# A change to a kernel

A Trainium2 kernel in raw Bass. Each change is traced through the code before it is run; then its result is given, and at the end why.

## The inputs

The reference program's inputs, by name, type and shape:

~~~text
x: float32 [128, 64, 128]
ctx_1024: float32 [128, 64, 128]
mask_BxS2_ff1: float32 [128, 64]
mask_BxS2_bk0: bool [128, 64]
g_xattn: float32 [4]
g_ffn: float32 [4]
L0_xattn_Wq: float32 [1024, 128]
L0_xattn_Wk: float32 [256, 128]
L0_xattn_Wv: float32 [256, 128]
L0_xattn_Wo: float32 [128, 1024]
L0_ffn_W_qkv: float32 [128, 384]
L0_ffn_b_qkv: float32 [384]
L0_ffn_W_gate: float32 [128, 8]
L0_ffn_b_gate: float32 [8]
L0_ffn_W_experts: float32 [8, 128, 128]
L0_ffn_b_experts: float32 [8, 128]
L1_xattn_Wq: float32 [128, 128]
L1_xattn_bq: float32 [128]
L1_xattn_Wk: float32 [128, 128]
L1_xattn_bk: float32 [128]
L1_xattn_Wv: float32 [128, 128]
L1_xattn_bv: float32 [128]
L1_xattn_Wo: float32 [128, 128]
L1_xattn_bo: float32 [128]
L1_ffn_sg: float32 [352, 128]
L1_ffn_su: float32 [352, 128]
L1_ffn_sd: float32 [128, 352]
L1_ffn_rg: float32 [7, 352, 128]
L1_ffn_ru: float32 [7, 352, 128]
L1_ffn_rd: float32 [7, 128, 352]
L1_ffn_wr: float32 [7, 128]
L1_ffn_rb: float32 [7]
L2_xattn_rms_scale: float32 [128]
L2_xattn_q_w: float32 [4, 128, 32]
L2_xattn_kv_w: float32 [2, 1, 128, 32]
L2_xattn_out_w: float32 [4, 32, 128]
L2_ffn_Wr: float32 [128, 8]
L2_ffn_br: float32 [8]
L2_ffn_W1: float32 [8, 128, 512]
L2_ffn_W2: float32 [8, 512, 128]
L3_xattn_Wq: float32 [128, 1024]
L3_xattn_Wk: float32 [128, 1024]
L3_xattn_Wv: float32 [128, 1024]
L3_xattn_Wo: float32 [1024, 128]
L3_ffn_W_r: float32 [128, 128]
L3_ffn_W_k: float32 [128, 128]
L3_ffn_W_v: float32 [128, 128]
L3_ffn_mu_r: float32 [128]
L3_ffn_mu_k: float32 [128]
~~~

## The kernel

This version passes the check below. Parts that the changes do not touch are left out, as marked.

~~~python
import itertools
from contextlib import ExitStack
import concourse.bass as bass
from concourse import mybir
ALU = mybir.AluOpType
ACT = mybir.ActivationFunctionType
F32 = mybir.dt.float32
F32R = mybir.dt.float32r
U8 = mybir.dt.uint8
U32 = mybir.dt.uint32
BF16 = mybir.dt.bfloat16
AX_X = mybir.AxisListType.X
P = 128
B, S, D = 128, 64, 128
NT = B * S // P
GT = 256
TPG = GT // P
BPG = GT // S
NG = B * S // GT
# ... lines 20 to 62 left out
TILES2 = B * S // GT + E_FF2 - 1
# ... lines 64 to 69 left out
class Layer:
    def __init__(self, n, name, order, uses, body_banks, heads=0, scale=1.0, cross=False,
# ... lines 72 to 78 left out
        for item, lag in order:
            if item[0] in ("L", "M", "H", "S", "P", "N"):
# ... lines 81 to 89 left out
        kind = name.rstrip("0123456789.")
# ... lines 91 to 93 left out
def make_layers():
    attention = {"T": 2, "A": 2}
    narrow = {"T": 2, "A": 1}
    l0x = Layer(0, "l0x", stages(
        "L++ T0- S0 T1- S1 P0 F+ A0- M++ Q0+ N0 K0+ A1- N1 Q1+ P1 Q2+ W0- Q3+ W1- V0+"),
        attention, (6, 7), 16, 64 ** -0.5, True)
    l0f = Layer(1, "l0f", stages(
        "T1- S0 F+ T0- QK+ L++ G+ S1 A0- P0 H+ P1 E0.0+ E0.1+ A1- C+ V0+ N0 N1 Z0+ E1.0+ E1.1+ M++ Z1+"),
        narrow, (6, 7), 16, 8 ** -0.5, False, E_FF0, 2)
    l1x = Layer(2, "l1x", stages(
        "F+ S0 QK+ S1 L++ T0- T1- N0 A0- A1- P0 P1 N1 M++ V+ X0- X1- W0- W1-"),
        narrow, (6, 7), 16, 8 ** -0.5, True)
    l1f = Layer(3, "l1f", [], {}, (0, 1, 2, 3), experts=E_FF1, top=2)
    l2x = Layer(4, "l2x", stages(
        "S0 L++ F+ S1 Q+ T0- T1- P0 A0- P1 A1- K+ N0 M++ X0- X1- N1 W0- V+ W1-"),
# ... lines 109 to 115 stand in the diff
class Group:
    def __init__(self, layer, pair, par):
        self.layer, self.pair, self.par = layer, pair, par
    def ahead(self, n):
        k = self.par + n
# ... lines 121 to 128 left out
        self.sem, self.per, self.base, n = sem, per, {}, self.credit
        for layer in layers:
# ... lines 131 to 133 left out
    def after(self, g, k):
        per = self.per[g.layer.name]
        return g.pair * (2 * per) + (self.base[g.layer.n] + g.par * per + k + 1)
class DmaStep:
# ... lines 138 to 140 left out
        for layer in layers:
            self.base[layer.n] = n
            n += per.get(layer.name, 0) * PAIRS
    def sem(self, g):
        return self.sems[g.par]
    def all(self, g):
        per = self.per[g.layer.name]
        return g.pair * per + (self.base[g.layer.n] + per)
# ... lines 149 to 153 left out
    def bank(self, g, u):
        return self.slots[(g.par * self.uses + u) % len(self.slots)]
# ... lines 156 to 159 left out
def build(nc, x_in, ctx_in, ctxT_in, mask1_in, mask2_in, small_in, late_in, w1_in, w2_in, out):
    layers = make_layers()
    L0X, L0F, L1X, L1F, L2X, L2F, L3X, L3F = layers
    base = {b: CREDIT for b in range(8)}
    bank_base = []
    for layer in layers:
        bank_base.append(dict(base))
        layer.front_ring = Ring((4, 5), len(layer.front), dict(base))
        layer.body_ring = Ring(layer.body_banks, len(layer.body), dict(base))
# ... lines 169 to 176 left out
    ctx = ExitStack()
    with ctx:
        def sb(name, shape, dt=F32):
            return ctx.enter_context(nc.sbuf_tensor(name, shape, dt))
        def step(name, **per):
            return Step(ctx.enter_context(nc.semaphore(name)), layers, per)
        def dma_step(name, **per):
            return DmaStep([ctx.enter_context(nc.semaphore(f"{name}{i}")) for i in range(2)], layers, per)
        ps = ctx.enter_context(nc.psum_tensor("ps", [P, 8, 512], F32))
# ... lines 186 to 191 left out
        xcT = sb("xcT", [P, 2, 2 * GT])
        qT = sb("qT", [P, 2, 8, GT])
        xhi = sb("xhi", [P, 2, GT])
        xlo = sb("xlo", [P, 2, GT])
# ... lines 196 to 220 left out
        with ExitStack() as shared:
            def sb_shared(name, shape):
                return shared.enter_context(nc.sbuf_tensor(name, shape, F32))
            arena_b = sb_shared("arena_b", [P, 8192])
            arena_a = sb_shared("arena_a", [P, 8192])
            probs = sb_shared("probs", [P, 2, TPG, 16 * S])
            pT = sb_shared("pT", [P, TPG, 8, P])
            oT = sb_shared("oT", [P, TPG, 8, P])
        with ExitStack() as shared:
            sb_shared("under_b", [P, 8192])
            parts = sb_shared("parts", [P, 8 * EXPERT1_UP])
            ring = sb_shared("ring", [P, 16384 - 8 * EXPERT1_UP])
# ... lines 233 to 238 stand in the diff
        parts_b = sb("parts_b", [P, 8192])
        xg, yg = xn, ctx_sb
        place = meta[:, 0:NT].bitcast(U32)
        back_to = meta[:, NT:2 * NT].bitcast(U32)
        weight = meta[:, 2 * NT:3 * NT]
# ... lines 244 to 270 left out
        table = sb("table", [1, 2, TILES2], U32)
# ... lines 272 to 277 left out
        scr_y = nc.dram_tensor("scr_y", (GT * TILES2, D), F32, kind="Internal")
        def w(name):
            a, b = SMALL_AT[name]
            return small[:, a:b]
        filled = [ctx.enter_context(nc.semaphore(f"filled{b}")) for b in range(8)]
        drained = [ctx.enter_context(nc.semaphore(f"drained{b}")) for b in range(8)]
        att = dict(l0x=2, l0f=2, l1x=2, l2x=2, l3x=2)
        all2 = dict(att, l3f=2)
        s_stats = step("s_stats", **dict(all2, l2x=4))
        s_aggr = step("s_aggr", **{k: 7 for k in all2})
        s_veps = step("s_veps", **dict({k: 1 for k in all2}, l2x=3))
        s_rstd = step("s_rstd", **{k: 1 for k in all2})
        s_xn = step("s_xn", **dict(all2, l2x=4))
# ... lines 291 to 296 stand in the diff
        s_exp = step("s_exp", l0x=2, l1x=2, l2x=2, l3x=2)
        s_sum = step("s_sum", l0x=2, l3x=2)
        s_rv = step("s_rv", **att)
        s_probs = step("s_probs", l0x=2, l0f=2, l3x=2)
        s_route = step("s_route", l0f=9)
        s_rexp = step("s_rexp", l0f=1)
        s_acc = step("s_acc", l0f=12)
        s_mix = step("s_mix", l3f=6)
        s_relu = step("s_relu", l3f=1)
        s_upd = step("s_upd", l0f=2, l1x=2, l3f=1)
        s_rank = step("s_rank", l0f=1)
        s_res = step("s_res", l2x=4, l3x=2)
        def sem(name):
            return ctx.enter_context(nc.semaphore(name))
# ... lines 311 to 320 left out
        m_down, m_out = sem("m_down"), sem("m_out")
# ... lines 322 to 333 left out
        s_small = ctx.enter_context(nc.semaphore("s_small"))
        s_bv = ctx.enter_context(nc.semaphore("s_bv"))
        s_ones = ctx.enter_context(nc.semaphore("s_ones"))
        s_swap = ctx.enter_context(nc.semaphore("s_swap"))
        s_rest = ctx.enter_context(nc.semaphore("s_rest"))
        s_x0 = ctx.enter_context(nc.semaphore("s_x0"))
        s_x = ctx.enter_context(nc.semaphore("s_x"))
        s_m1 = ctx.enter_context(nc.semaphore("s_m1"))
        s_m2 = ctx.enter_context(nc.semaphore("s_m2"))
        s_w1 = ctx.enter_context(nc.semaphore("s_w1"))
        s_hi = ctx.enter_context(nc.semaphore("s_hi"))
        s_lo = ctx.enter_context(nc.semaphore("s_lo"))
        s_late = ctx.enter_context(nc.semaphore("s_late"))
        s_w2 = ctx.enter_context(nc.semaphore("s_w2"))
        s_const = ctx.enter_context(nc.semaphore("s_const"))
        s_zero = ctx.enter_context(nc.semaphore("s_zero"))
        s_tanh = ctx.enter_context(nc.semaphore("s_tanh"))
        s_mask = ctx.enter_context(nc.semaphore("s_mask"))
        s_onemu = ctx.enter_context(nc.semaphore("s_onemu"))
        s_scale = ctx.enter_context(nc.semaphore("s_scale"))
# ... lines 354 to 360 stand in the diff
            return arena_b[:, par * 4096:par * 4096 + 2048].rearrange("p (c b k) -> p c b k", b=BPG, k=S)
        def v_heads(layer, par):
            nc2 = 2 if layer is L0X else 8
            arena = arena_a[:, par * 4096:par * 4096 + BPG * nc2 * S]
            return arena.rearrange("p (b c k) -> p b c k", b=BPG, k=S)
# ... lines 366 to 376 left out
        def as_r(ap):
            return ap.bitcast(F32R)
# ... lines 379 to 382 left out
                a = (e - 1) % 8 * EXPERT1_UP
                return parts[:, a:a + UP1]
            return parts_b[:, 2 * e * UP2:(2 * e + 1) * UP2]
        def up_lo(layer, e):
            if layer is L1F:
# ... lines 388 to 393 stand in the diff
        xT_ring = [qT[:, 0, 4:8, :].rearrange("p c t -> p (c t)"), qT[:, 1, 4:8, :].rearrange("p c t -> p (c t)"),
                   xcT[:, :, :].rearrange("p a t -> p (a t)")]
        xg1 = xcT[:, :, :].rearrange("p a t -> p (a t)").rearrange("p (k t d) -> p k t d", k=XG1, d=D)
        xn_all = arena_b[:, :].rearrange("p (n d) -> p n d", d=D)
        def up_pair(e):
# ... lines 399 to 403 left out
        def bank(b, n=512):
            return ps[:, b, 0:n]
# ... lines 406 to 438 left out
        block = ctx.enter_context(nc.Block())
        @block.sync
        def _(sp):
# ... lines 442 to 445 left out
            for s in (s_ctx, s_kspread):
# ... lines 447 to 478 left out
            def do(layer, item, g):
                if item == ("L", 0) and layer.cross:
                    if layer is L2X:
                        sp.wait_ge(s_xn.sem, s_xn.after(g.back(2), 3))
                        sp.dma_start(ctx_sb[:, g.par, :, :],
                                     ctx_v[:, bass.ds(g.tile(0), TPG), :]).then_inc(s_ctx.sem(g), 16)
                    else:
# ... lines 486 to 488 left out
                        sp.dma_start(xcT[:, g.par, GT:2 * GT],
                                     ctxT_in[:, bass.ds(g.tile(0) * P, GT)]).then_inc(s_ctx.sem(g), 16)
# ... lines 491 to 495 left out
                if item == ("VF", 0):
                    sp.wait_ge(s_upd.sem, s_upd.after(g, 0))
# ... lines 498 to 510 left out
            def store_tile(i):
                sp.wait_ge(m_out, i + 1)
# ... lines 513 to 583 left out
        def _(pool):
# ... lines 585 to 596 left out
            def start(layer):
# ... lines 598 to 609 left out
                if layer is L3X:
                    pool.wait_ge(m_out, TILES2)
                    pool.wait_ge(m_back, 1)
                    for i in range(2):
                        pool.wait_ge(m_y[i], 16 * ((TILES2 + 1 - i) // 2))
                    gather(0)
            def gather(n):
                g = Group(L3X, n // 2, n % 2)
                if n >= 2:
                    pool.wait_ge(s_res.sem, s_res.after(g.back(2), 1))
                for t in range(TPG):
                    tile = n * TPG + t
                    pool.indirect_dma_start(
                        out=yg[:, g.par, t, :], out_offset=None, in_=scr_y[:, :],
                        in_offset=bass.IndirectOffsetOnAxis(ap=back_to[:, tile:tile + 1], axis=0),
                        bounds_check=GT * TILES2 - 1, oob_is_err=False).then_inc(m_got[n % 2], 16)
            def gather_pair(n):
                g = Group(L2X, n // 2, n % 2)
                if n >= 2:
                    pool.wait_ge(s_res.sem, s_res.after(g.back(2), 3))
# ... lines 630 to 686 left out
            def do(layer, item, g):
                if item == ("L", 0):
# ... lines 689 to 694 left out
                    if layer is L3X and g.tile(0) // TPG + 1 < NG:
# ... lines 696 to 698 left out
                if item == ("G", 0):
                    n = TPG * layer.experts
                    pool.wait_ge(s_route.sem, s_route.after(g, 1))
                    pool.tensor_tensor(route[:, 1, 0:n], e_base[:, 0:n], route[:, 0, 0:n],
                                       ALU.pow).then_inc(s_rexp.sem, 1)
                if item[0] == "N" and layer in (L0X, L0F, L3X):
                    t, nh = item[1], layer.heads
                    pool.wait_ge(s_rv.sem, s_rv.after(g, t))
                    pr = probs[:, g.par, t, 0:nh * S].rearrange("p (h k) -> p h k", k=S)
                    pool.tensor_tensor(pr, pr, rv[:, t, 0:nh].unsqueeze(2).to_broadcast([P, nh, S]),
                                       ALU.mult).then_inc(s_probs.sem, 1)
            traverse(pool, do, start, top2, dispatch, unrolled=(L2X, L3X))
        @block.tensor
        def _(pe):
# ... lines 713 to 718 left out
            def last_uses(layer, kinds):
                return [v for v, item in enumerate(layer.front) if item[0] in kinds][-2:]
            def mm(o, lhsT, rhs, start=True, stop=True):
                return nc.tensor.matmul(o, lhsT, rhs, start=start, stop=stop, skip_group_check=True)
            def start(layer):
# ... lines 724 to 730 left out
                    pe.wait_ge(s_w1, 16)
                if layer is L2F:
                    for b in range(8):
                        pe.wait_ge(drained[b], bank_base[5][b])
                    pe.wait_ge(s_w2, 16)
# ... lines 736 to 742 stand in the diff
                kind, j = item[0:2]
                xT = xcT[:, g.par, 0:GT]
                cT = xcT[:, g.par, GT:2 * GT]
                if u == 1:
                    wait_drained(ring, g, 0)
                if kind == "E":
                    i = item[2]
                    b = take(ring, g, u)
                    mm(bank(b), xT[:, j * P:(j + 1) * P],
# ... lines 752 to 755 left out
                if kind == "F":
# ... lines 757 to 762 left out
                            last = nc.tensor.transpose(o[:, GT + t * P:GT + (t + 1) * P], ctxn[:, g.par, t, :], ident)
                    last.then_inc(filled[b], 1)
                    return
                if layer.cross and layer is not L2X and kind in ("QK", "K", "V"):
                    pe.wait_ge(s_ctx.sem(g), s_ctx.all(g))
# ... lines 768 to 778 stand in the diff
                        last = mm(o[:, i * GT:(i + 1) * GT], ww[:, i * P:(i + 1) * P], xT if kind == "Q" else cT)
                elif kind == "QK":
                    mm(o[:, 0:GT], w(layer.name + "_wq"), xT)
                    last = mm(o[:, GT:2 * GT], w(layer.name + "_wk"), cT if layer.cross else xT)
# ... lines 783 to 788 stand in the diff
                        for half in range(2):
                            ww = wv if layer is L2X else wv[:, half * n:(half + 1) * n]
                            last = mm(o[half * S:(half + 1) * S, i * n:(i + 1) * n],
                                      src[:, q * S:(q + 1) * S], ww)
                elif kind == "G":
                    ne = layer.experts
                    for t in range(TPG):
                        last = mm(o[:, t * ne:(t + 1) * ne], xT[:, t * P:(t + 1) * P], w(layer.name + "_wg"))
                elif kind == "C":
                    pe.wait_ge(s_route.sem, s_route.after(g, 8))
                    for t in range(TPG):
                        last = nc.tensor.transpose(o[0:8, t * P:(t + 1) * P], comb[:, g.par, t, :], ident)
                elif kind == "Z":
                    wait_drained(ring, g, layer.use(("C", 0)))
                    last = mm(o[:, 0:D], combT[0:8, g.par, j * P:(j + 1) * P], w("l0f_be")[0:8, :])
                last.then_inc(filled[b], 1)
            def heads_times_values(layer, g, t, u, ut):
# ... lines 806 to 811 left out
                for c, half, hb in itertools.product(range(n), range(2), range(2)):
# ... lines 813 to 815 left out
                    last = mm(bank(banks[half])[to, c * w0:(c + 1) * w0],
# ... lines 817 to 820 left out
            def do(layer, item, g):
                ring, fr = layer.body_ring, layer.front_ring
                kind = item[0]
                if kind in ("L", "M", "H", "P", "N"):
# ... lines 825 to 829 left out
                xT = xcT[:, g.par, 0:GT]
                if kind == "S":
# ... lines 832 to 834 left out
                    if t == 0:
                        for v in last_uses(layer, ("Q", "K", "QK")):
                            wait_drained(fr, g, v)
                        if layer in (L0F, L1X):
                            pe.wait_ge(s_kspread.sem(g), s_kspread.all(g))
# ... lines 840 to 863 left out
                elif kind == "T":
                    t = item[1]
                    if layer in (L0X, L0F, L3X):
                        pe.wait_ge(s_probs.sem, s_probs.after(g, t))
                    else:
                        pe.wait_ge(s_exp.sem, s_exp.after(g, t))
# ... lines 870 to 877 left out
                elif kind == "A":
                    t = item[1]
                    ut = layer.use(("T", t))
                    if t == 0:
                        for v in last_uses(layer, ("V",)):
                            wait_drained(fr, g, v)
# ... lines 884 to 929 left out
                elif kind == "KF":
                    pe.wait_ge(s_mix.sem, s_mix.after(g, 5))
                    b = take(ring, g, u)
                    mm(bank(b)[:, 0:GT], w("l3f_wk"), qT[:, g.par, 1, :]).then_inc(filled[b], 1)
# ... lines 934 to 938 left out
                elif kind == "VF":
                    pe.wait_ge(s_relu.sem, s_relu.after(g, 0))
# ... lines 941 to 971 left out
            def up_unit(u, weights):
                pe.wait_ge(n_xlo, u + 1)
                for c in range(3):
# ... lines 975 to 977 left out
                    for i in range(2):
                        a = r0 + i * I_FF
                        hi, lo = (as_r(weights[:, b + a:b + a + n]) for b in (0, UP1))
# ... lines 981 to 1004 left out
            def top2():
                pe.wait_ge(s_lo, 1)
                shared = parts[:, 7 * EXPERT1_UP:8 * EXPERT1_UP]
# ... lines 1008 to 1065 left out
            def up(i):
                pe.wait_ge(m_xlo, i + 1)
                pe.wait_ge(m_w[i % 4], 16 * (i // 4 + 1))
                for j in range(2):
                    if i >= 2:
                        pe.wait_ge(m_act, 2 * (i - 2) + j + 1)
                    for k in range(2):
                        a = (2 * j + k) * P
                        hi, lo = (as_r(wbuf[:, i % 4, a + n:a + n + P]) for n in (0, FFN2))
# ... lines 1075 to 1077 left out
                        last = mm(o, lo, as_r(xhi[:, i % 2, :]), start=False)
                    last.then_inc(m_up, 1)
            def down(i, e):
                pe.wait_ge(m_act, 2 * i + 2)
                if i >= 2:
                    pe.wait_ge(m_out, i - 1)
                for t in range(TPG):
                    for c in range(4):
                        last = mm(bank(4 + i % 2)[:, t * D:(t + 1) * D], qT[:, i % 2, c, t * P:(t + 1) * P],
                                  w2_sb[:, bass.ds(e + (FFN2 + c * D), D)], start=c == 0, stop=c == 3)
                last.then_inc(m_down, 1)
            def experts():
# ... lines 1090 to 1096 left out
                for i in range(TILES2):
                    if i + 1 < TILES2:
# ... lines 1099 to 1104 left out
                e = pe.value_load(table[0:1, 1, TILES2 - 1:TILES2], min_val=0, max_val=EXPERT2 * (E_FF2 - 1))
                down(TILES2 - 1, e)
            traverse(pe, do, start, top2, experts)
        @block.scalar
        def _(act):
            def wait_filled(ring, g, u):
                b = ring.bank(g, u)
                act.wait_ge(filled[b], ring.count(g, u))
                return b
            def wait_drained(ring, g, u):
                act.wait_ge(drained[ring.bank(g, u)], ring.count(g, u))
            def start(layer):
# ... lines 1117 to 1120 left out
                if layer is L1X:
# ... lines 1122 to 1125 left out
                    for b in L0F.body_banks:
                        act.wait_ge(drained[b], bank_base[2][b])
                    nc.scalar.dma_start(small[:, LATE_AT:LATE_AT + 1024 * len(LATE)], late_in).then_inc(s_late, 16)
                if layer is L2X:
                    act.wait_ge(n_out, UNIT0 + TILES1)
# ... lines 1131 to 1136 stand in the diff
                if layer in (L1F, L2F):
                    for b in layers[layer.n - 1].body_banks:
                        act.wait_ge(drained[b], bank_base[layer.n][b])
                    if layer is L1F:
                        act.wait_ge(s_w1, 16)
                    else:
                        act.wait_ge(s_w2, 16)
                    for e in range(8):
                        nc.scalar.activation(as_r(up_hi(layer, e)), up_full(layer, e), ACT.Copy).then_inc(s_hi, 1)
            def do(layer, item, g):
                ring, fr = layer.body_ring, layer.front_ring
                kind = item[0]
                if kind in ("L", "M", "H", "N", "S"):
                    return
                u = layer.use(item) if kind != "P" else None
                if kind == "F":
                    b = wait_filled(fr, g, u)
# ... lines 1154 to 1159 stand in the diff
                    b = wait_filled(fr, g, u)
                    j = item[1]
                    nc.scalar.activation(qT[:, g.par, 2 * j:2 * j + 2, :].rearrange("p c t -> p (c t)"), bank(b),
                                         ACT.Copy).then_inc(drained[b], 1)
                elif kind == "QK":
                    b = wait_filled(fr, g, u)
                    act.wait_ge(s_kspread.sem(g.back(2)), s_kspread.all(g.back(2)))
# ... lines 1167 to 1170 left out
                elif kind == "V" and layer in (L0X, L3X):
                    b = wait_filled(fr, g, u)
                    j = item[1]
                    o = arena_a[:, g.par * 4096 + j * 512:g.par * 4096 + (j + 1) * 512]
                    last = nc.scalar.activation(o, bank(b), ACT.Copy)
                    last.then_inc(drained[b], 1)
                elif kind == "V" and layer is L1X:
                    b = wait_filled(fr, g, u)
                    for half in range(2):
                        rows = slice(half * S, (half + 1) * S)
                        last = nc.scalar.activation(v_small(g.par)[rows, :, :, half * 8:(half + 1) * 8],
                                                    bank(b)[rows, 0:BPG * 64].rearrange("p (q c d) -> p q c d", c=8, d=8),
                                                    ACT.Copy)
                    last.then_inc(drained[b], 1)
                elif kind == "V" and layer is L2X:
                    b = wait_filled(fr, g, u)
                    for half in range(2):
                        rows = slice(half * S, (half + 1) * S)
                        last = nc.scalar.activation(v_rope(g.par)[rows, :, half * 32:(half + 1) * 32],
                                                    bank(b)[rows, 0:BPG * 32].rearrange("p (q d) -> p q d", d=32),
                                                    ACT.Copy)
                    last.then_inc(drained[b], 1)
                elif kind == "C":
                    b = wait_filled(fr, g, u)
                    nc.scalar.activation(combT[:, g.par, :], bank(b, GT)[0:8, :], ACT.Copy).then_inc(drained[b], 1)
                elif kind == "P" and layer is L0F:
                    t = item[1]
                    act.wait_ge(s_sub.sem, s_sub.after(g, t))
                    act.wait_ge(s_rv.sem, s_rv.after(g.back(1), t))
# ... lines 1200 to 1206 left out
                elif kind == "P":
# ... lines 1208 to 1213 left out
                    nc.scalar.activation(pr, pr, ACT.Exp, scale=layer.scale).then_inc(s_exp.sem, 1)
                elif kind == "T":
                    t = item[1]
                    for j in range(layer.uses["T"]):
                        b = wait_filled(ring, g, u + j)
                        n = min(4, layer.heads * S // P)
                        nc.scalar.activation(pT[:, t, 4 * j:4 * j + n, :].rearrange("p c t -> p (c t)"),
                                             bank(b, n * P), ACT.Copy).then_inc(drained[b], 1)
# ... lines 1222 to 1230 left out
                elif kind == "X":
# ... lines 1232 to 1236 left out
                    else:
                        nc.scalar.activation(oT[:, t, 0, :], bank(b, P), ACT.Copy).then_inc(drained[b], 1)
                elif kind == "RF":
                    b = wait_filled(ring, g, u)
                    act.wait_ge(s_upd.sem, s_upd.after(g.back(2), 0))
                    nc.scalar.activation(acc[:, g.par, :, :].rearrange("p t d -> p (t d)"), bank(b, GT),
                                         ACT.Sigmoid).then_inc(drained[b], 1)
            def turned(i):
# ... lines 1245 to 1247 left out
                nc.scalar.activation(as_r(xhi[:, i % 2, :]), bank(6 + i % 2, GT), ACT.Copy).then_inc(m_xhi, 1)
            def experts():
                for c in range(NCHUNK):
                    if c >= 2:
                        act.wait_ge(m_logit, c - 1)
                    for q in range(2):
                        act.wait_ge(m_xt, 2 * c + q + 1)
                        nc.scalar.activation(xT_chunk[:, c % 2, q * 512:(q + 1) * 512], bank(4 + q),
                                             ACT.Copy).then_inc(m_xtev, 1)
# ... lines 1257 to 1273 left out
            def split(u, src):
                if u >= 2:
                    act.wait_ge(n_up, 3 * (u - 2) + 3)
                nc.scalar.activation(as_r(xhi[:, u % 2, :]), src, ACT.Copy).then_inc(n_xhi, 1)
# ... lines 1278 to 1283 left out
            def top2():
                for c in range(NCHUNK + 2):
                    if c < NCHUNK:
# ... lines 1287 to 1289 left out
                        for q in range(2):
                            act.wait_ge(n_xt, 2 * c + q + 1)
                            nc.scalar.activation(xT_ring[c % 3][:, q * 512:(q + 1) * 512], bank(4 + q),
                                                 ACT.Copy).then_inc(n_xtev, 1)
# ... lines 1294 to 1307 left out
        def _(dve):
            def wait_filled(ring, g, u):
                b = ring.bank(g, u)
                dve.wait_ge(filled[b], ring.count(g, u))
                return b
            def xt(g, t):
                return x_sb[:, bass.ds(g.tile(t), 1), :].rearrange("p a d -> p (a d)")
            def start(layer):
                if layer is not L0X:
                    dve.wait_ge(s_upd.sem, s_upd.base[layer.n])
# ... lines 1318 to 1326 left out
                if layer is L0F:
# ... lines 1328 to 1334 left out
                    for i, mu in enumerate(("l3f_mur", "l3f_muk")):
# ... lines 1336 to 1341 left out
                if layer is L2X:
# ... lines 1343 to 1347 left out
                    dve.wait_ge(s_zero, 4)
                    for half in range(2):
                        rows = slice(half * S, (half + 1) * S)
                        for par in range(2):
                            dve.memset(v_rope(par)[rows, :, 64 + half:65 + half], 1.0).then_inc(s_ones, 1)
# ... lines 1353 to 1358 stand in the diff
                    for e in range(8):
                        dve.wait_ge(s_hi, e + 1)
                        dve.tensor_tensor(as_r(up_lo(layer, e)), up_full(layer, e), up_hi(layer, e),
                                          ALU.subtract).then_inc(s_lo, 1)
                if layer is L0X:
# ... lines 1364 to 1368 left out
            def statistics(layer, g):
                rms = layer is L2X
                if rms:
                    n = g.tile(0) // TPG
                    dve.wait_ge(n_got[n % 2], 64 * (n // 2 + 1))
                    for k, t in itertools.product(range(2), range(TPG)):
                        at = k * NT + n * TPG + t
                        if k == 1:
                            dve.wait_ge(s_res.sem, s_res.after(g, t))
                        dve.scalar_tensor_tensor(out=xt(g, t), in0=yg1[:, g.par, k, t, :],
                                                 scalar=weight1[:, at:at + 1], in1=xt(g, t),
                                                 op0=ALU.mult, op1=ALU.add).then_inc(s_res.sem, 1)
                    dve.wait_ge(s_res.sem, s_res.after(g, 3))
                if layer is L3X:
                    dve.wait_ge(m_got[g.par], 32 * (g.pair + 1))
                    for t in range(TPG):
                        dve.scalar_tensor_tensor(out=xt(g, t), in0=yg[:, g.par, t, :],
                                                 scalar=weight[:, bass.ds(g.tile(t), 1)], in1=xt(g, t),
                                                 op0=ALU.mult, op1=ALU.add).then_inc(s_res.sem, 1)
                    dve.wait_ge(s_res.sem, s_res.after(g, 1))
                dve.wait_ge(s_xn.sem, s_xn.after(g.back(1), 3 if rms else 1))
                if rms:
                    dve.wait_ge(s_ctx.sem(g), s_ctx.all(g))
# ... lines 1392 to 1401 left out
                dve.tensor_tensor(diff, me, mo, ALU.subtract).then_inc(s_aggr.sem, 1)
# ... lines 1403 to 1421 left out
            def normalise(layer, g):
                dve.wait_ge(s_rstd.sem, s_rstd.after(g, 0))
                wait_drained(layer.front_ring, g.back(2), 0)
                for t in range(TPG):
                    dve.tensor_scalar(xn[:, g.par, t, :], xt(g, t), mv[:, t, 0:1], rstd[:, t:t + 1],
                                      ALU.subtract, ALU.mult).then_inc(s_xn.sem, 1)
# ... lines 1428 to 1433 left out
            def routing(layer, g, b):
# ... lines 1435 to 1438 left out
                def chain(ins):
                    ins.then_inc(s_route.sem, 1)
                    dve.wait_ge(s_route.sem, s_route.after(g, k[0]))
# ... lines 1442 to 1452 left out
                dve.wait_ge(s_rexp.sem, s_rexp.after(g, 0))
# ... lines 1454 to 1465 left out
                dve.tensor_reduce(r(6), gt, AX_X, ALU.add).then_inc(s_rank.sem, 1)
                dve.wait_ge(s_rank.sem, s_rank.after(g, 0))
# ... lines 1468 to 1471 left out
            def softmax(layer, g, t):
# ... lines 1473 to 1482 left out
                if layer in (L1X, L2X):
# ... lines 1484 to 1490 left out
                    dve.tensor_tensor(pr, pr, mb, ALU.subtract).then_inc(s_sub.sem, 1)
# ... lines 1492 to 1496 left out
                else:
                    dve.tensor_reduce(m, sc, AX_X, ALU.max).then_inc(s_mx.sem, 1)
                    dve.wait_ge(s_mx.sem, s_mx.after(g, t))
                    dve.tensor_tensor(probs[:, g.par, t, :].rearrange("p (c a k) -> p a c k", a=2, k=S),
                                      score_bank(b).rearrange("p (a c k) -> p a c k", a=2, k=S),
                                      m.rearrange("p (a c) -> p a c", a=2).unsqueeze(3).to_broadcast([P, 2, 8, S]),
                                      ALU.subtract).then_inc(drained[b], 1)
            def softmax_sum(layer, g, t):
# ... lines 1505 to 1508 left out
                if layer is L0F:
                    wait_drained(layer.score_ring, g, t)
                    dve.reciprocal(rv[:, t, 0:nh], sm[:, t, 0:nh]).then_inc(s_rv.sem, 1)
                    return
                dve.wait_ge(s_exp.sem, s_exp.after(g, t))
                dve.tensor_reduce(sm[:, t, 0:nh], pr, AX_X, ALU.add).then_inc(s_sum.sem, 1)
                dve.wait_ge(s_sum.sem, s_sum.after(g, t))
                dve.reciprocal(rv[:, t, 0:nh], sm[:, t, 0:nh]).then_inc(s_rv.sem, 1)
# ... lines 1517 to 1519 left out
            def do(layer, item, g):
                ring, fr = layer.body_ring, layer.front_ring
                kind = item[0]
                u = layer.use(item) if kind not in ("L", "M", "H", "S", "P", "N") else None
                if kind == "L":
                    if layer is L0X and type(g.pair) is int and (g.pair, g.par) == (1, 0):
                        dve.wait_ge(s_x, 16)
                    statistics(layer, g)
                elif kind == "M":
# ... lines 1529 to 1534 stand in the diff
                    routing(layer, g, None)
                elif kind == "K" and layer is not L2X:
                    b = wait_filled(fr, g, u)
                    j = item[1]
                    last = dve.tensor_copy(arena_b[:, g.par * 4096 + j * 512:g.par * 4096 + (j + 1) * 512], bank(b))
                    last.then_inc(drained[b], 1)
                elif kind in ("Q", "K") and layer is L2X:
                    b = wait_filled(fr, g, u)
# ... lines 1543 to 1561 left out
                elif kind == "V" and layer is L0F:
                    b = wait_filled(fr, g, u)
# ... lines 1564 to 1570 left out
                elif kind == "G":
                    routing(layer, g, wait_filled(fr, g, u))
                elif kind == "S":
                    softmax(layer, g, item[1])
                elif kind == "A" and layer in (L0F, L1X, L2X):
# ... lines 1576 to 1579 left out
                    if layer is L0F:
                        src = bank(b, c * 2 * e).rearrange("p (c b e) -> p c b e", b=2, e=e)
                        wait_drained(fr, g, layer.use(("Z", t)))
# ... lines 1583 to 1589 left out
                        residual(layer, g, t, o_sb[:, t, :]).then_inc(s_upd.sem, 1)
# ... lines 1591 to 1593 left out
                    dve.reciprocal(inv, src[:, :, :, e:e + 2]).then_inc(s_rv.sem, 1)
                    dve.wait_ge(s_rv.sem, s_rv.after(g, t))
# ... lines 1596 to 1602 left out
                elif kind == "E":
                    t, j = item[1:]
                    if j == 0:
                        dve.wait_ge(s_upd.sem, s_upd.after(g.back(2), t))
                    a = acc[:, g.par, t, :]
                    b = wait_filled(fr, g, u)
                    for i in range(4):
# ... lines 1610 to 1616 left out
                        if i < 3:
                            add.then_inc(s_acc.sem, 1)
                            dve.wait_ge(s_acc.sem, s_acc.after(g, 6 * t + 3 * j + i))
                        else:
                            add.then_inc(drained[b], 1)
                            wait_drained(fr, g, u)
                elif kind == "Z":
                    t = item[1]
                    b = wait_filled(fr, g, u)
                    a = acc[:, g.par, t, :]
                    dve.tensor_tensor(a, bank(b, D), a, ALU.add).then_inc(drained[b], 1)
                elif kind == "W":
                    t = item[1]
                    b = wait_filled(ring, g, u)
                    if layer is L1X:
                        dve.tensor_tensor(acc[:, g.par, t, :], bank(b, D), w("l1x_bo"), ALU.add).then_inc(drained[b], 1)
                        wait_drained(ring, g, u)
                        residual(layer, g, t, acc[:, g.par, t, :]).then_inc(s_upd.sem, 1)
                    else:
                        residual(layer, g, t, bank(b, D)).then_inc(drained[b], 1)
                elif kind == "KF":
# ... lines 1638 to 1640 left out
                    dve.tensor_tensor(qT[:, g.par, 3, :], qT[:, g.par, 2, :], qT[:, g.par, 2, :],
                                      ALU.mult).then_inc(s_relu.sem, 1)
                elif kind == "VF":
# ... lines 1644 to 1650 left out
                    dve.scalar_tensor_tensor(out=xg, in0=a, scalar=tgate[:, layer.n:layer.n + 1],
                                             in1=xg, op0=ALU.mult, op1=ALU.add).then_inc(s_upd.sem, 1)
            def mix(g):
# ... lines 1654 to 1656 left out
                xT = v(xcT[:, g.par, 0:GT])
                for i, mu in enumerate(("l3f_mur", "l3f_muk")):
# ... lines 1659 to 1661 left out
                    dve.tensor_scalar(prev, xT, onemu[:, i:i + 1], None, ALU.mult).then_inc(s_mix.sem, 1)
                    dve.tensor_scalar(o[:, :, 0:1], xT[:, :, 0:1], m, None, ALU.mult).then_inc(s_mix.sem, 1)
                    dve.wait_ge(s_mix.sem, s_mix.after(g, 3 * i))
                    dve.scalar_tensor_tensor(out=o[:, :, 1:S], in0=xT[:, :, 1:S], scalar=m, in1=prev[:, :, 0:S - 1],
                                             op0=ALU.mult, op1=ALU.add).then_inc(s_mix.sem, 1)
# ... lines 1667 to 1685 left out
            def chunk_norm(c, ready, dst, done):
                dve.wait_ge(ready, c + 1)
                for t in range(CHUNK):
                    dve.tensor_scalar(dst(c * CHUNK + t), x_sb[:, c * CHUNK + t, :], mmean[:, c % 2, t:t + 1],
                                      mrstd[:, c % 2, t:t + 1], ALU.subtract, ALU.mult).then_inc(done, 1)
# ... lines 1691 to 1759 left out
            def gate_pair(c):
# ... lines 1761 to 1782 left out
                dve.tensor_tensor(weight1[:, NT + c * CHUNK:NT + (c + 1) * CHUNK], top[:, 16:24], top[:, 0:8],
                                  ALU.subtract).then_inc(n_diff, 1)
# ... lines 1785 to 1817 left out
            def remainder(u, src):
                dve.wait_ge(n_xhi, u + 1)
                dve.tensor_tensor(as_r(xlo[:, u % 2, :]), src, xhi[:, u % 2, :], ALU.subtract).then_inc(n_xlo, 1)
# ... lines 1821 to 1899 left out
            def rest(i):
                dve.wait_ge(m_xhi, i + 1)
                dve.tensor_tensor(as_r(xlo[:, i % 2, :]), bank(6 + i % 2, GT), xhi[:, i % 2, :],
                                  ALU.subtract).then_inc(m_xlo, 1)
            def result(i):
# ... lines 1905 to 1907 left out
                dve.tensor_copy(acc[:, i % 2, :, :].rearrange("p t d -> p (t d)"), bank(4 + i % 2, GT)).then_inc(m_out, 1)
            def experts():
                for k in range(NCHUNK + 4):
# ... lines 1911 to 1920 left out
                    if k < E_FF2:
                        dve.wait_ge(s_hi, 8 + k + 1)
                        dve.tensor_tensor(as_r(up_lo(L2F, k)), up_full(L2F, k), up_hi(L2F, k),
                                          ALU.subtract).then_inc(s_lo, 1)
# ... lines 1925 to 2026 left out
~~~

## The check

Each version is built for the chip and then run in the instruction-level simulator with its race detector on. The run must end, and the outputs must be finite and agree with the reference within bounds. A version can fail by a data race, a semaphore race, a deadlock, NaN or inf, wrong values, a read of memory that it has not written, or a refusal by the build. The simulator fills memory that was never written with NaN and refuses most reads of bytes that still belong to an earlier tile.

## Change 1, to the kernel above

~~~diff
--- before.py
+++ after.py
@@ -109,7 +109,7 @@
         {"T": 1, "A": 1}, (6, 7), 4, 32 ** -0.5, True)
     l2f = Layer(5, "l2f", [], {}, (0, 1, 2, 3), experts=E_FF2, top=1)
     l3x = Layer(6, "l3x", stages(
-        "T0- S0 T1- F+ P0 S1 Q2+ N0 Q0+ A0- K2+ P1 Q1+ A1- V2+ N1 K0+ W0- Q3+ K3+ L++ V0+ W1- M++ V3+ K1+ V1+"),
+        "F+ T0- S0 T1- P0 S1 Q2+ N0 Q0+ A0- K2+ P1 Q1+ A1- V2+ N1 K0+ W0- Q3+ K3+ L++ V0+ W1- M++ V3+ K1+ V1+"),
         attention, (6, 7), 16, 64 ** -0.5, True)
     l3f = Layer(7, "l3f", stages("KF L++ F+ M++ RF VF"), {}, (0, 1, 2))
     return [l0x, l0f, l1x, l1f, l2x, l2f, l3x, l3f]
@@ -233,6 +233,11 @@
         with ExitStack() as shared:
             sb_shared("under_parts", [P, 8192 + 8 * EXPERT1_UP])
             wbuf1 = sb_shared("wbuf1", [P, WG, EXPERT1_UP])
+        with ExitStack() as shared:
+            sb_shared("under_q", [P, 2048])
+            q_parts = sb_shared("q_parts", [P, 2048])
+            sb_shared("under_k", [P, 6144])
+            k_parts = sb_shared("k_parts", [P, 2048])
         wbuf = sb("wbuf", [P, 4, 2 * FFN2])
         wbuf_rest = sb("wbuf_rest", [P, 4096])
         sb("parts_a", [P, 8192])
@@ -291,6 +296,10 @@
         s_ctx = dma_step("s_ctx", l0x=16, l1x=16, l2x=16, l3x=16)
         s_kspread = dma_step("s_kspread", l0f=256, l1x=256)
         s_rope = step("s_rope", l2x=4)
+        s_xhi = step("s_xhi", l3x=1)
+        s_xcopy = step("s_xcopy", l3x=1)
+        s_whi = ctx.enter_context(nc.semaphore("s_whi"))
+        s_wlo = ctx.enter_context(nc.semaphore("s_wlo"))
         s_mx = step("s_mx", **att)
         s_masked = step("s_masked", l1x=2, l2x=2)
         s_sub = step("s_sub", l0f=2, l1x=2, l2x=2)
@@ -354,7 +363,7 @@
         s_out = ctx.enter_context(nc.semaphore("s_out"))
         s_ready = ctx.enter_context(nc.semaphore("s_ready"))
         steps = [s_stats, s_aggr, s_veps, s_rstd, s_xn, s_rope, s_mx, s_masked, s_sub,
-                 s_exp, s_sum, s_rv, s_probs, s_route, s_rexp, s_acc, s_mix, s_relu, s_upd, s_rank, s_res]
+                 s_exp, s_sum, s_rv, s_probs, s_route, s_rexp, s_acc, s_mix, s_relu, s_upd, s_rank, s_res, s_xhi, s_xcopy]
         ident = w("ident")
         wo_swapped = arena_b[:, 6144:7168]
         def k_heads(par):
@@ -388,6 +397,9 @@
                 a = (e - 1) % 8 * EXPERT1_UP + UP1
                 return parts[:, a:a + UP1]
             return parts_b[:, (2 * e + 1) * UP2:(2 * e + 2) * UP2]
+        split_layers = (L3X,)
+        def halves(buf):
+            return as_r(buf[:, 0:1024]), as_r(buf[:, 1024:2048])
         w1_sb = arena_b
         w2_sb = arena_a
         xT_chunk = qT[:, :, 0:4, :].rearrange("p a c t -> p a (c t)")
@@ -736,7 +748,13 @@
                 if layer is L3X:
                     pe.wait_ge(s_late, 16)
                     pe.wait_ge(s_swap, 64)
+                    pe.wait_ge(s_wlo, 2)
                     pe.wait_ge(m_out, TILES2)
+            def mm3(o, weights, a, n, par):
+                hi, lo = (part[:, a:a + n] for part in halves(weights))
+                mm(o, hi, as_r(xhi[:, par, :]), stop=False)
+                mm(o, hi, as_r(xlo[:, par, :]), start=False, stop=False)
+                return mm(o, lo, as_r(xhi[:, par, :]), start=False)
             def front(layer, item, g):
                 ring = layer.front_ring
                 u = layer.use(item)
@@ -768,11 +786,17 @@
                 if kind == "Q" and layer is not L2X:
                     for i in range(2):
                         c = 2 * j + i
-                        last = mm(o[:, i * GT:(i + 1) * GT], w(layer.name + "_wq")[:, c * P:(c + 1) * P], xT)
+                        if layer in split_layers:
+                            last = mm3(o[:, i * GT:(i + 1) * GT], q_parts, c * P, P, g.par)
+                        else:
+                            last = mm(o[:, i * GT:(i + 1) * GT], w(layer.name + "_wq")[:, c * P:(c + 1) * P], xT)
                 elif kind == "K" and layer is not L2X:
                     for i in range(2):
                         c = 2 * j + i
-                        last = mm(o[:, i * GT:(i + 1) * GT], w(layer.name + "_wk")[:, c * P:(c + 1) * P], cT)
+                        if layer is L3X:
+                            last = mm3(o[:, i * GT:(i + 1) * GT], k_parts, c * P, P, g.par)
+                        else:
+                            last = mm(o[:, i * GT:(i + 1) * GT], w(layer.name + "_wk")[:, c * P:(c + 1) * P], cT)
                 elif kind == "Q" or kind == "K":
                     ww = w("l2x_wq") if kind == "Q" else w("l2x_wk")
                     for i in range(2):
@@ -783,6 +807,8 @@
                 elif kind == "V":
                     src = cT if layer.cross else xT
                     wv = w(layer.name + "_wv")
+                    if layer is L3X:
+                        pe.wait_ge(s_xcopy.sem, s_xcopy.after(g, 0))
                     seqs = [j] if layer is L3X else range(BPG)
                     n = {"l3x": 512, "l0x": 128, "l0f": 64, "l1x": 64, "l2x": 32}[layer.name]
                     for i, q in enumerate(seqs):
@@ -1131,6 +1157,11 @@
                     nc.scalar.dma_start(w2_sb[:, :], w2_in).then_inc(s_w2, 16)
                     act.wait_ge(s_scale, 1)
                     act.wait_ge(s_ones, 6)
+                if layer is L3X:
+                    act.wait_ge(m_out, TILES2)
+                    act.wait_ge(s_late, 16)
+                    for name, buf in (("q", q_parts), ("k", k_parts)):
+                        nc.scalar.activation(halves(buf)[0], w("l3x_w" + name), ACT.Copy).then_inc(s_whi, 1)
                 if layer is L0F:
                     act.wait_ge(s_zero, 2)
                     act.wait_ge(s_rest, 16)
@@ -1154,6 +1185,10 @@
                     if layer is L2X:
                         nc.scalar.activation(xcT[:, g.par, :], bank(b), ACT.Identity,
                                              scale=rms_gain[:, 0:1]).then_inc(drained[b], 1)
+                    elif layer in split_layers:
+                        nc.scalar.activation(as_r(xhi[:, g.par, :]), bank(b, GT), ACT.Copy).then_inc(s_xhi.sem, 1)
+                        if layer is L3X:
+                            nc.scalar.activation(xcT[:, g.par, 0:GT], bank(b, GT), ACT.Copy).then_inc(s_xcopy.sem, 1)
                     else:
                         nc.scalar.activation(xcT[:, g.par, 0:GT], bank(b, GT), ACT.Copy).then_inc(drained[b], 1)
                 elif kind == "Q" and layer is not L2X:
@@ -1353,6 +1388,11 @@
                     dve.wait_ge(s_m2, 32)
                     dve.tensor_scalar(masked[:, :, :], masked[:, :, :], 0.0, None, ALU.is_equal).then_inc(s_mask, 1)
                     dve.wait_ge(s_mask, 2)
+                if layer is L3X:
+                    for i, (name, buf) in enumerate((("q", q_parts), ("k", k_parts))):
+                        dve.wait_ge(s_whi, 0 + i + 1)
+                        dve.tensor_tensor(halves(buf)[1], w("l3x_w" + name), buf[:, 0:1024],
+                                          ALU.subtract).then_inc(s_wlo, 1)
                 if layer is L1F:
                     dve.memset(both1[:, :, :], 0.0).then_inc(n_const, 1)
                     dve.wait_ge(n_const, 1)
@@ -1529,6 +1569,11 @@
                     normalise(layer, g)
                 elif kind == "F" and layer is L3F:
                     mix(g)
+                elif kind == "F" and layer in split_layers:
+                    b = wait_filled(fr, g, u)
+                    dve.wait_ge(s_xhi.sem, s_xhi.after(g, 0))
+                    dve.tensor_tensor(as_r(xlo[:, g.par, :]), bank(b, GT), xhi[:, g.par, :],
+                                      ALU.subtract).then_inc(drained[b], 1)
                 elif kind == "N":
                     softmax_sum(layer, g, item[1])
                 elif kind == "H":
~~~

### Trace

1. The hunks in order.
   - l3x schedule: `F+` moves from after `T1-` to the front.
   - Overlay: `q_parts`, `k_parts`, 2048 columns each, laid over the arenas.
   - Semaphores: `s_xhi`, `s_xcopy` (one step per group in l3x), `s_whi`, `s_wlo`; the two steps join `steps`.
   - `split_layers`, `halves`: two 1024-column F32R views.
   - PE: `s_wlo >= 2` at the start of L3X; `mm3`; Q and K use it; V waits on `s_xcopy`.
   - ACT: high halves of the weights; `F` writes `xhi`, then `xcT`, both from the front bank.
   - DVE: low halves of the weights; `F` writes `xlo` and increments `drained[b]`.

2. Overlay placement. `arena_b` holds columns 0..8191 of the shared region and `arena_a` 8192..16383. `q_parts` follows 2048 columns, so it is `arena_b` 2048..4095. `k_parts` follows 2048+2048+6144 = 10240, so it is `arena_a` 2048..4095. L3X K writes `g.par * 4096 + j * 512` for j = 0..3: `arena_b` 0..2047 and 4096..6143. V writes the same ranges of `arena_a`. `wo_swapped` is 6144..7167 of `arena_b`. No overlap in this layer, and 4096 columns under existing arenas add no space.

3. Do earlier tenants still read there? `w2_sb` is `arena_a`, read by `down`. ACT waits `m_out >= TILES2`; `result` copies the down banks, which follow every down matmul. It also waits `s_late` before reading the small weights. DVE waits `s_whi` 1, then 2, before the subtractions, and PE waits `s_wlo >= 2`. Both halves have a writer before their first read.

4. Operands. The high parts are written through `as_r` by ACT and the low parts through `as_r` by DVE; `xhi` and `xlo` likewise. `mm3` slices 128 weight columns against 256 moving columns, and a Q unit fills 2 x 256 = 512 fp32, one bank. Its flags are start, then two accumulations; the second column half starts only after the first is finished, so clearing the bank's bits loses nothing. Legal and numerically complete.

5. Reuse of `xhi[par]` and `xlo[par]`. Could F of group 2 overwrite what group 0's K1 still reads? ACT and DVE first wait for PE's F transpose of group 2. PE issues it after group 0's Q and K matmuls, and the Trainium skill's TensorE page, "TensorE: Matmul & The Clock Gate", states that matmuls start and complete in program order. That closes the reuse.

6. Counts. `s_xhi` and `s_xcopy` get one increment per group, and `after(g, 0)` asks for one more per group; both are in `steps`, whose credits the existing step objects receive. V's wait needs ACT's F, which precedes the V evacuation on ACT. Moving F forward needs `xn` from `M++`, issued in an earlier trip, and front banks drained by units already issued. No cycle appears in the printed lines.

7. The release of the front bank. ACT issues, on bank b:
   `activation(as_r(xhi...), bank(b, GT)...).then_inc(s_xhi.sem, 1)` and then
   `activation(xcT[:, g.par, 0:GT], bank(b, GT)...).then_inc(s_xcopy.sem, 1)`.
   DVE waits `s_xhi.after(g, 0)`, reads `bank(b, GT)` and increments `drained[b]`. Does anything make `drained[b]` wait for the second ACT read? DVE has no wait on `s_xcopy`, and ACT adds no `drained` increment here. The release covers only the first ACT read and the DVE read.

8. Front uses by hand, group 0. The front list is F, Q2, Q0, K2, Q1, V2, K0, Q3, K3, V0, V3, K1, V1, 13 units on banks (4, 5). F takes 4, Q2 takes 5, Q0 takes 4. In the first trip only the `+` items exist for group 0, so PE runs F, Q2, Q0. At u == 1 it waits for F's drain; Q0 takes bank 4, whose last user is F, again the DVE increment. The first wait on `s_xcopy` is in V2, unit 5, after Q0 has already written bank 4. So Q0's matmul write and ACT's second read of bank 4 have no edge between them.

9. Might another wait supply that edge? In a steady trip PE runs F+, T0-, S0, T1-, S1, Q2+, Q0+. T0 takes body banks 6 and 7, T1 takes them again, so T1 waits for ACT's evacuation of T0, which lies after the second copy on the in-order ACT queue. That orders the middle and late groups. Group 0 has no T before Q0. For group 1, F is use 13, bank 5, and Q0 is use 15, bank 5; the T items of group -1 do not exist, while S0 and S1 of group 0 depend on the Q/K drains of group 0, all older than ACT's F of group 1. The edge is missing for the first groups.

10. The two readers themselves. After `s_xhi`, DVE reads bank b for `xlo` while ACT reads the same bank and the same 128 partitions for `xcT`. Nothing orders those either, in any group. The PSUM page, "PSUM — Partial Sum Buffer", says two engines on one bank and quadrant at once collide, reads against reads included. If only read against write is counted, step 8 remains.

11. Does the second copy matter for values? Q and K now use `xhi`/`xlo`, K drawing on the projected side that `mm3` is given: `mm3` always takes `xhi[:, par, :]`. The passing K line used `cT`, which for a cross layer is `xcT[:, par, GT:2 * GT]`, the context. L3X is built with `True` for `cross`, as `item == ("L", 0) and layer.cross` loads its ctxT. The new `xhi` is taken from the first GT columns of F's bank, the normalised x. K would thus be computed from x instead of context. Both new K operands come from x, so the keys are wrong in every group, finite and different.

12. Step 11 rests on L3X being cross. The Layer line prints `attention, (6, 7), 16, 64 ** -0.5, True`, and `s_ctx` lists `l3x=16`, with the ctxT transfer in the branch for layers other than L2X. V keeps `src = cT if layer.cross`. The context reading holds, so wrong keys follow on any schedule.

13. Forecast. The key projection of L3X takes its moving operand from the wrong tensor, certain in every run that finishes. The bank release in steps 8 to 10 is a race on PSUM banks 4 and 5, with no ordering edge in the first groups; a detector reports it during the run, before any output is compared. The race is expected to be met first, with wrong values as the alternative if the detector lets those accesses by.

Verdict before the run: it fails with a data race (chance of passing: 3 in 100).

### Result

The version failed with a data race.

~~~text
PsumBankConflict: PSUM bank conflict (core 0): DVE READ(ps) and the earlier Activation READ(ps) both use PSUM bank 4, partitions 0-31, and nothing orders them: the earlier instruction is Activation instruction #3205 and engine DVE is only synchronized with Activation instructions through #3204.
Prior Instruction I-22097 : ACT Activation out=[dt.float32@xcT_set:[[1024, 128], [1, 256]]] in=[dt.float32@ps_set+2048:[[4096, 128], [1, 256]], 0, 1, 0] func=ActivationFunctionType.Copy  update:S[s_xcopy]++1
Current Instruction I-29549 : DVE TensorTensor wait:S[s_xhi]>=65 out=[dt.float32r@xlo_set:[[512, 128], [1, 256]]] in=[dt.float32@ps_set+2048:[[4096, 128], [1, 256]], dt.float32@xhi_set:[[512, 128], [1, 256]]] op=AluOpType.subtract  update:S[drained4]++1
~~~

## Trying a fix

Step 10: ACT #3205, the `xcT` copy that increments `s_xcopy`, and the DVE subtraction, which waits only for `s_xhi` >= 65 (#3204), share bank 4. The subtraction needs `s_xcopy`. Step 11's wrong K operand is mended too, by splitting the context, so K keeps `mm3`.

~~~diff
--- before.py
+++ after.py
@@ -239,4 +239,6 @@
             sb_shared("under_k", [P, 6144])
             k_parts = sb_shared("k_parts", [P, 2048])
+            sb_shared("under_c", [P, 2048])
+            c_parts = sb_shared("c_parts", [P, 2048])
         wbuf = sb("wbuf", [P, 4, 2 * FFN2])
         wbuf_rest = sb("wbuf_rest", [P, 4096])
@@ -297,5 +299,5 @@
         s_kspread = dma_step("s_kspread", l0f=256, l1x=256)
         s_rope = step("s_rope", l2x=4)
-        s_xhi = step("s_xhi", l3x=1)
+        s_xhi = step("s_xhi", l3x=2)
         s_xcopy = step("s_xcopy", l3x=1)
         s_whi = ctx.enter_context(nc.semaphore("s_whi"))
@@ -401,4 +403,6 @@
         def halves(buf):
             return as_r(buf[:, 0:1024]), as_r(buf[:, 1024:2048])
+        def c_split(par):
+            return [part[:, par * GT:(par + 1) * GT] for part in halves(c_parts)]
         w1_sb = arena_b
         w2_sb = arena_a
@@ -751,9 +755,9 @@
                     pe.wait_ge(s_wlo, 2)
                     pe.wait_ge(m_out, TILES2)
-            def mm3(o, weights, a, n, par):
+            def mm3(o, weights, a, n, xh, xl):
                 hi, lo = (part[:, a:a + n] for part in halves(weights))
-                mm(o, hi, as_r(xhi[:, par, :]), stop=False)
-                mm(o, hi, as_r(xlo[:, par, :]), start=False, stop=False)
-                return mm(o, lo, as_r(xhi[:, par, :]), start=False)
+                mm(o, hi, xh, stop=False)
+                mm(o, hi, xl, start=False, stop=False)
+                return mm(o, lo, xh, start=False)
             def front(layer, item, g):
                 ring = layer.front_ring
@@ -788,5 +792,6 @@
                         c = 2 * j + i
                         if layer in split_layers:
-                            last = mm3(o[:, i * GT:(i + 1) * GT], q_parts, c * P, P, g.par)
+                            last = mm3(o[:, i * GT:(i + 1) * GT], q_parts, c * P, P,
+                                       as_r(xhi[:, g.par, :]), as_r(xlo[:, g.par, :]))
                         else:
                             last = mm(o[:, i * GT:(i + 1) * GT], w(layer.name + "_wq")[:, c * P:(c + 1) * P], xT)
@@ -795,5 +800,5 @@
                         c = 2 * j + i
                         if layer is L3X:
-                            last = mm3(o[:, i * GT:(i + 1) * GT], k_parts, c * P, P, g.par)
+                            last = mm3(o[:, i * GT:(i + 1) * GT], k_parts, c * P, P, *c_split(g.par))
                         else:
                             last = mm(o[:, i * GT:(i + 1) * GT], w(layer.name + "_wk")[:, c * P:(c + 1) * P], cT)
@@ -1189,4 +1194,7 @@
                         nc.scalar.activation(as_r(xhi[:, g.par, :]), bank(b, GT), ACT.Copy).then_inc(s_xhi.sem, 1)
                         if layer is L3X:
+                            act.wait_ge(s_ctx.sem(g), s_ctx.all(g))
+                            nc.scalar.activation(c_split(g.par)[0], xcT[:, g.par, GT:2 * GT],
+                                                 ACT.Copy).then_inc(s_xhi.sem, 1)
                             nc.scalar.activation(xcT[:, g.par, 0:GT], bank(b, GT), ACT.Copy).then_inc(s_xcopy.sem, 1)
                     else:
@@ -1572,5 +1580,8 @@
                 elif kind == "F" and layer in split_layers:
                     b = wait_filled(fr, g, u)
-                    dve.wait_ge(s_xhi.sem, s_xhi.after(g, 0))
+                    dve.wait_ge(s_xhi.sem, s_xhi.after(g, 1))
+                    dve.wait_ge(s_xcopy.sem, s_xcopy.after(g, 0))
+                    dve.tensor_tensor(c_split(g.par)[1], xcT[:, g.par, GT:2 * GT],
+                                      c_parts[:, g.par * GT:(g.par + 1) * GT], ALU.subtract)
                     dve.tensor_tensor(as_r(xlo[:, g.par, :]), bank(b, GT), xhi[:, g.par, :],
                                       ALU.subtract).then_inc(drained[b], 1)
~~~

The new wait puts DVE behind both ACT reads, so `drained[b]` releases the bank after all three. The context halves precede F's drain, which PE awaits before Q2 and thus before K. `c_parts` fills `arena_a` 6144..8191, unused by L3X's K and V; `s_xhi` now counts two per group. The main risk is the left-out wait before the context DMA: it must cover PE's last V and the ACT and DVE reads of that buffer, which likely holds. An unprinted arena user is a smaller one. Chance of passing: 77 in 100.

The patched version passed the check.

The run confirms that the waits and the context split satisfy the check; the patched version was not run on a chip. It cures the fault: ACT's second bank read now precedes DVE's. Given up: `xlo`, and so Q, also waits for the context transfer. The printed L3X lines never read the `xcT` copy, so if no left-out line reads it, it could go, together with both waits on `s_xcopy`, V's and DVE's. That the SP wait suffices and that nothing else in L3X uses those arena columns was assumed of left-out lines, and no hunk was tested alone.

## Why change 1 failed

The deciding rule comes from the Trainium skill's "PSUM — Partial Sum Buffer": two engines may not access one bank and quadrant at the same time, even for reads. Before the change F in L3X had a single evacuation, an ACT activation that itself incremented `drained[b]`, so no second reader existed.

A chip would be harmed whenever the reads overlap: the page measured ACT-read with DVE-read collisions giving status 1004 and mostly wrong data.

The trace in hindsight. The forecast was right, and step 10 decided it.

Step 4's "numerically complete" is false for K. The moving operand there is `xhi` and `xlo`, split from x, where the passing line used `cT`, the context; step 11 corrects it.

The wrong keys of steps 11 and 12 were not run by themselves. The patched version lacks them, because K takes `*c_split(g.par)`.

The early release of the bank to Q0 in steps 7 to 9 was not reported. Those steps rest partly on `take`, whose lines are left out. In the patched version DVE waits for `s_xcopy` before it increments `drained[b]`, so that hazard is gone too.

To carry over. When one evacuation of a PSUM bank becomes reads on two engines, check that waits order each access of one engine against each access of the other; a wait for the value that an engine needs may cover only one of them. Read against read on one bank and quadrant counts.
